# A change to a kernel

A Trainium2 kernel in Tile for eight cores. Each change is traced through the code before it is run; then its result is given, and at the end why.

## The kernel

This version passes the check below.

~~~python
import concourse.tile as tile
from concourse import mybir, bass
from concourse.libnrt import (PhysicalAddress, get_dma_mask_from_physical,
                              logical_to_physical_core_id)
from concourse.masks import make_identity
POOL = mybir.EngineType.Pool
GROUPS = [list(range(8))]
BF, F32 = mybir.dt.bfloat16, mybir.dt.float32
ACT = mybir.ActivationFunctionType
ALU = mybir.AluOpType
S = 196
F = 8 * S
EPS = 1e-5
N_ROOT = 2
N_PEER = (128 - N_ROOT) // 7
REST = N_PEER - N_ROOT
SLOTS = 5
NEAR, FAR = (1, 2, 3), (4, 5, 6, 7)
def input_shard_spec():
    return {}
def route(arm):
    rank = arm.logical % 8
    me = int(arm) % 128
    root = logical_to_physical_core_id(arm.logical - rank, arm.node_id_4)
    pa = PhysicalAddress.from_phys(root, node_id=arm.node_id_4)
    mask = 0 if rank == 0 else get_dma_mask_from_physical(me, root)
    return rank, mask, {"pid": pa.pnc, "routing_id": pa.rid}
def leaves(arm):
    me = int(arm) % 128
    to = []
    for r in range(1, 8):
        phys = logical_to_physical_core_id(arm.logical + r, arm.node_id_4)
        pa = PhysicalAddress.from_phys(phys, node_id=arm.node_id_4)
        mask = get_dma_mask_from_physical(me, phys)
        to.append((mask & -mask, {"pid": pa.pnc, "routing_id": pa.rid}))
    return to
def image_of(rank, n):
    return N_ROOT * rank + n if n < N_ROOT else REST * rank + 8 * N_ROOT - REST - N_ROOT + n
def kernel(tc, ins, outs):
    nc = tc.nc
    v, act, pe = nc.vector, nc.scalar, nc.tensor
    xv = ins["x"].rearrange("n (p k) h w -> n p (k h w)", k=8)
    ov = outs[0].rearrange("n (p k) h w -> n p (k h w)", k=8)
    w1, w2, w3 = (ins[f"L1_conv_w{i}"] for i in (1, 2, 3))
    from contextlib import ExitStack
    with ExitStack() as es:
        const = es.enter_context(tc.sbuf_pool(name="const", bufs=1))
        work = es.enter_context(tc.sbuf_pool(name="work", bufs=2))
        small = es.enter_context(tc.sbuf_pool(name="small", bufs=3))
        psum = es.enter_context(tc.psum_pool(name="psum", bufs=2))
        pid = nc.sync.partition_id()
        bases = nc.sync.snap(pid * N_ROOT), nc.sync.snap(pid * REST)
        near = [const.tile([128, 3, F], BF, name=f"near{b}") for b in range(SLOTS)]
        far = [const.tile([128, 4, F], BF, name=f"far{b}") for b in range(SLOTS)]
        w1n = const.tile([128, 2, 1024], BF, name="w1n")
        w2n = const.tile([128, 2, 256 * 9], BF, name="w2n")
        w3n = const.tile([128, 8, 256], BF, name="w3n")
        xb = [const.tile([128, F], BF, name=f"x{b}") for b in range(N_ROOT)]
        xt = {}
        def load(n):
            xt[n] = xb[n % N_ROOT]
            return dict(out=xt[n][:], in_=xv[bass.ds(image_of(0, n) + bases[n >= N_ROOT], 1)].rearrange("n p f -> p (n f)"))
        nc.sync.dma_start(**load(0))
        nc.scalar.dma_start(out=w1n[:], in_=w1.rearrange("(p j) c h w -> p j (c h w)", j=2))
        nc.sync.dma_start(out=w2n[:], in_=w2.rearrange("(p j) i h w -> p j (i h w)", j=2))
        nc.scalar.dma_start(out=w3n[:], in_=w3.rearrange("(p k) i h w -> p k (i h w)", k=8))
        nc.sync.dma_start(**load(1))
        inv, sh = {}, {}
        for i, k in ((1, 2), (2, 2), (3, 8)):
            raw = const.tile([128, 4, k], BF, name=f"bn{i}")
            for a, c in enumerate("gbmv"):
                nc.gpsimd.dma_start(out=raw[:, a], in_=ins[f"L1_conv_{c}{i}"].rearrange("(p k) -> p k", k=k))
            inv[i] = const.tile([128, k], F32, name=f"inv{i}")
            sh[i] = const.tile([128, k], F32, name=f"sh{i}")
            sd = const.tile([128, k], F32, name=f"sd{i}")
            v.tensor_scalar(out=sd[:], in0=raw[:, 3], scalar1=EPS, scalar2=None, op0=ALU.add)
            act.activation(out=sd[:], in_=sd[:], func=ACT.Sqrt)
            v.reciprocal(out=sd[:], in_=sd[:])
            v.tensor_tensor(out=inv[i][:], in0=sd[:], in1=raw[:, 0], op=ALU.mult)
            v.tensor_tensor(out=sd[:], in0=inv[i][:], in1=raw[:, 2], op=ALU.mult)
            v.tensor_tensor(out=sh[i][:], in0=raw[:, 1], in1=sd[:], op=ALU.subtract)
        eps = const.tile([128, 1], F32, name="eps")
        v.memset(eps[:], EPS)
        ident = const.tile([128, 128], BF, name="ident")
        make_identity(nc, ident[:])
        avg = const.tile([128, 128], F32, name="avg")
        v.tensor_copy(out=avg[:].rearrange("p (g f) -> p g f", f=4),
                      in_=ident[:].rearrange("p (g f) -> p g f", f=4)[:, :, 0:1].to_broadcast([128, 32, 4]))
        g4 = const.tile([128, 128], F32, name="g4")
        v.memset(g4[:], 0.25)
        nc.gpsimd.affine_select(out=g4[:].rearrange("p (g f) -> p g f", f=4), in_=g4[:].rearrange("p (g f) -> p g f", f=4),
                                pattern=[[-4, 32], [0, 4]], compare_op=ALU.is_ge, fill=0.0, base=0, channel_multiplier=1)
        nc.gpsimd.affine_select(out=g4[:].rearrange("p (g f) -> p g f", f=4), in_=g4[:].rearrange("p (g f) -> p g f", f=4),
                                pattern=[[4, 32], [0, 4]], compare_op=ALU.is_ge, fill=0.0, base=3, channel_multiplier=-1)
        pads = [const.tile([128, 2, 16, 16], BF, name=f"pad{b}") for b in range(3)]
        for p in pads:
            nc.gpsimd.memset(p[:], 0.0)
        w1t = const.tile([128, 8, 256], BF, name="w1t")
        w2t = const.tile([128, 2, 9, 256], BF, name="w2t")
        w3t = const.tile([128, 2, 1024], BF, name="w3t")
        def turn(dst, blocks, engine):
            ps = psum.tile([128, len(blocks), 128], BF, name="tp", tag="tp", bufs=1)
            for b, blk in enumerate(blocks):
                pe.transpose(ps[:, b], blk, ident[:])
            if engine is act:
                act.copy(out=dst, in_=ps[:])
            else:
                v.tensor_copy(out=dst, in_=ps[:])
        w1b = w1n[:].rearrange("p j (q k) -> p j k q", k=8)
        w2b = w2n[:].rearrange("p j (q i t) -> p j i t q", i=2, t=9)
        w3b = w3n[:].rearrange("p k (q j) -> p k j q", j=2)
        def turn_w1():
            for h in range(2):
                turn(w1t[:, 4 * h:4 * h + 4].rearrange("p k (j o) -> p (k j) o", j=2),
                     [w1b[:, j, k] for k in range(4 * h, 4 * h + 4) for j in range(2)], (act, v)[h])
        def turn_w2():
            for i in range(2):
                for t0 in (0, 3, 6):
                    turn(w2t[:, i, t0:t0 + 3].rearrange("p t (j o) -> p (t j) o", j=2),
                         [w2b[:, j, i, t] for t in range(t0, t0 + 3) for j in range(2)], (act, v)[(t0 // 3 + i) % 2])
        def turn_w3():
            for j in range(2):
                turn(w3t[:, j].rearrange("p (k o) -> p k o", k=8), [w3b[:, k, j] for k in range(8)], (act, v)[j])
        xn, xa, h2, ot = {}, {}, {}, {}
        def norm(n):
            x = xt[n]
            st = small.tile([128, 4, 6], F32, name="st")
            for c in range(4):
                v.bn_stats(out=st[:, c], in_=x[:, c * 392:(c + 1) * 392])
            mv = small.tile([128, 2], F32, name="mv")
            v.bn_aggr(out=mv[:], in_=st[:].rearrange("p c s -> p (c s)"))
            v.scalar_tensor_tensor(out=mv[:, 1:2], in0=mv[:, 0:1], scalar=mv[:, 0:1], in1=mv[:, 1:2],
                                   op0=ALU.mult, op1=ALU.add)
            ps = psum.tile([128, 2], F32, name="gs", tag="gs", bufs=1)
            pe.matmul(ps[:], g4[:], mv[:], start=True, stop=True)
            m = small.tile([128, 2], F32, name="m")
            v.tensor_copy(out=m[:], in_=ps[:])
            c = small.tile([128, 12], F32, name="c")
            nv, sd, a, w, s, A, nm, bn, B = (c[:, i:i + 1] for i in range(9))
            v.scalar_tensor_tensor(out=nv, in0=m[:, 0:1], scalar=m[:, 0:1], in1=m[:, 1:2], op0=ALU.mult, op1=ALU.subtract)
            v.tensor_scalar(out=nv, in0=nv, scalar1=0.0, scalar2=None, op0=ALU.min)
            v.tensor_scalar(out=nm, in0=m[:, 0:1], scalar1=-1.0, scalar2=None, op0=ALU.mult)
            act.activation(out=sd, in_=nv, func=ACT.Sqrt, scale=-1.0, bias=eps[:])
            v.reciprocal(out=a, in_=sd)
            v.tensor_scalar(out=a, in0=a, scalar1=1.0 / S, scalar2=1.0, op0=ALU.mult, op1=ALU.add)
            v.scalar_tensor_tensor(out=w, in0=nv, scalar=a, in1=a, op0=ALU.mult, op1=ALU.mult)
            act.activation(out=sd, in_=w, func=ACT.Sqrt, scale=-1.0, bias=eps[:])
            v.reciprocal(out=s, in_=sd)
            v.tensor_tensor(out=s, in0=s, in1=a, op=ALU.mult)
            v.tensor_tensor(out=bn, in0=s, in1=nm, op=ALU.mult)
            xn[n] = work.tile([128, 8, S], BF, name="xn")
            v.tensor_scalar(out=xn[n][:].rearrange("p k s -> p (k s)"), in0=x[:], scalar1=s, scalar2=bn, op0=ALU.mult, op1=ALU.add)
            v.tensor_tensor(out=A, in0=s, in1=a, op=ALU.add)
            v.scalar_tensor_tensor(out=B, in0=A, scalar=1.0, in1=nm, op0=ALU.subtract, op1=ALU.mult)
            xa[n] = work.tile([128, F], BF, name="xa", bufs=3)
            act.activation(out=xa[n][:], in_=x[:], func=ACT.Identity, scale=A, bias=B)
        def conv1(n):
            ps = psum.tile([128, 2, S], F32, name="c1", tag="c1", bufs=1)
            for j in range(2):
                for k in range(8):
                    pe.matmul(ps[:, j], w1t[:, k, j * 128:(j + 1) * 128], xn[n][:, k], start=k == 0, stop=k == 7)
            sq = work.tile([128, 2, S], BF, name="sq")
            act.activation(out=sq[:], in_=ps[:], func=ACT.Square, bias=1.0)
            for j in range(2):
                v.tensor_scalar(out=pads[n % 3][:, j, 1:15, 1:15], in0=sq[:, j].rearrange("p (h w) -> p h w", w=14),
                                scalar1=inv[1][:, j:j + 1], scalar2=sh[1][:, j:j + 1], op0=ALU.mult, op1=ALU.add)
        def conv2(n):
            ps = psum.tile([128, 2, S], F32, name="c2", tag="c2", bufs=1)
            for j in range(2):
                last = None
                for i in range(2):
                    for t in range(9):
                        dy, dx = divmod(t, 3)
                        pe.matmul(ps[:, j].rearrange("p (h w) -> p h w", w=14), w2t[:, i, t, j * 128:(j + 1) * 128],
                                  pads[n % 3][:, i, dy:dy + 14, dx:dx + 14],
                                  start=i == 0 and t == 0, stop=i == 1 and t == 8)
            sq = work.tile([128, 2, S], BF, name="sq2")
            act.activation(out=sq[:], in_=ps[:], func=ACT.Square, bias=1.0)
            h2[n] = work.tile([128, 2, S], BF, name="h2")
            for j in range(2):
                v.tensor_scalar(out=h2[n][:, j], in0=sq[:, j], scalar1=inv[2][:, j:j + 1], scalar2=sh[2][:, j:j + 1],
                                op0=ALU.mult, op1=ALU.add)
        def conv3(n):
            t = work.tile([128, 8, S], BF, name="t")
            for q in range(2):
                ps = psum.tile([128, 2, 512], F32, name="c3", tag="c3", bufs=2)
                for k4 in range(4):
                    k = q * 4 + k4
                    dst = ps[:, k4 // 2, (k4 % 2) * S:(k4 % 2 + 1) * S]
                    for j in range(2):
                        pe.matmul(dst, w3t[:, j, k * 128:(k + 1) * 128], h2[n][:, j], start=j == 0, stop=j == 1)
                act.activation(out=t[:, q * 4:q * 4 + 4].rearrange("p (b e) s -> p b (e s)", e=2),
                               in_=ps[:, :, 0:2 * S], func=ACT.Square, bias=1.0)
            for k in range(8):
                v.tensor_scalar(out=t[:, k], in0=t[:, k], scalar1=inv[3][:, k:k + 1], scalar2=sh[3][:, k:k + 1],
                                op0=ALU.mult, op1=ALU.add)
            ot[n] = work.tile([128, F], BF, name="ot", bufs=4)
            v.tensor_tensor(out=ot[n][:], in0=t[:].rearrange("p k s -> p (k s)"), in1=xa[n][:], op=ALU.add)
        with tc.collective(replica_groups=GROUPS, shared_outs=[l[:] for l in near + far], sems=3 * SLOTS) as cc:
            dn, df, free = (cc.sems[i * SLOTS:(i + 1) * SLOTS] for i in range(3))
            def send(n):
                b = n % SLOTS
                for arm in tc.SwitchCoreId([POOL], n=128):
                    rank, mask, dst = route(arm)
                    if rank == 0:
                        if n == 0:
                            cc.wait_entry_barrier(synchronizes=[])
                        if n >= SLOTS:
                            for m, d in leaves(arm):
                                cc.remote_sem_update(free[b], dma_engine_mask=m, release=[near[b][:], far[b][:]], **d)
                        cc.wait_inc(dn[b], 48, acquire=[near[b][:]])
                        cc.wait_inc(df[b], 32, acquire=[far[b][:]])
                        continue
                    if n >= SLOTS:
                        cc.wait_inc(free[b], 1, block_collective=True)
                    if rank in NEAR:
                        cc.remote_dma(near[b][:, rank - 1], ot[n][:], remote_sem=dn[b], dma_engine_mask=mask, **dst)
                    else:
                        cc.remote_dma(far[b][:, rank - 4], ot[n][:], remote_sem=df[b], dma_engine_mask=mask, **dst)
            def move(n, nxt):
                nxt = nxt if N_ROOT <= nxt < N_PEER else None
                ld = load(nxt) if nxt is not None else None
                with tc.If(pid == 0) as c:
                    if n is not None:
                        b = n % SLOTS
                        if n < N_ROOT:
                            nc.sync.dma_start(out=ov[image_of(0, n)], in_=ot[n][:])
                        for r in NEAR:
                            nc.sync.dma_start(out=ov[image_of(r, n)], in_=near[b][:, r - 1])
                        for r in FAR:
                            nc.sync.dma_start(out=ov[image_of(r, n)], in_=far[b][:, r - 4])
                if ld is not None:
                    with c.Else():
                        nc.sync.dma_start(**ld)
            norm(0)
            turn_w1()
            conv1(0)
            norm(1)
            turn_w2()
            move(None, 2)
            for i in range(N_PEER + 1):
                if i == 1:
                    turn_w3()
                if i + 1 < N_PEER:
                    conv1(i + 1)
                if i >= 1:
                    conv3(i - 1)
                    send(i - 1)
                if i < N_PEER:
                    conv2(i)
                if i + 2 < N_PEER:
                    norm(i + 2)
                move(i - 1 if i >= 1 else None, i + 3)
~~~

## The check

Each version is built for the chip and then run in the instruction-level simulator with its race detector on. The run must end, and the outputs must be finite and agree with the reference within bounds. A version can fail by a data race, a semaphore race, a deadlock, NaN or inf, wrong values, a read of memory that it has not written, or a refusal by the build. The simulator fills memory that was never written with NaN and refuses most reads of bytes that still belong to an earlier tile. Tile gives a tile its slot at its first write; tiles of one tag take their slots in the order in which the code first writes them, while other ready work may be reordered; a deadlock over slots is found when the kernel is built.

## Change 1, to the kernel above

~~~diff
--- before.py
+++ after.py
@@ -60,34 +60,23 @@
         def load(n):
             xt[n] = xb[n % N_ROOT]
             return dict(out=xt[n][:], in_=xv[bass.ds(image_of(0, n) + bases[n >= N_ROOT], 1)].rearrange("n p f -> p (n f)"))
-        nc.sync.dma_start(**load(0))
-        nc.scalar.dma_start(out=w1n[:], in_=w1.rearrange("(p j) c h w -> p j (c h w)", j=2))
-        nc.sync.dma_start(out=w2n[:], in_=w2.rearrange("(p j) i h w -> p j (i h w)", j=2))
-        nc.scalar.dma_start(out=w3n[:], in_=w3.rearrange("(p k) i h w -> p k (i h w)", k=8))
-        nc.sync.dma_start(**load(1))
-        inv, sh = {}, {}
-        for i, k in ((1, 2), (2, 2), (3, 8)):
-            raw = const.tile([128, 4, k], BF, name=f"bn{i}")
-            for a, c in enumerate("gbmv"):
-                nc.gpsimd.dma_start(out=raw[:, a], in_=ins[f"L1_conv_{c}{i}"].rearrange("(p k) -> p k", k=k))
-            inv[i] = const.tile([128, k], F32, name=f"inv{i}")
-            sh[i] = const.tile([128, k], F32, name=f"sh{i}")
-            sd = const.tile([128, k], F32, name=f"sd{i}")
-            v.tensor_scalar(out=sd[:], in0=raw[:, 3], scalar1=EPS, scalar2=None, op0=ALU.add)
-            act.activation(out=sd[:], in_=sd[:], func=ACT.Sqrt)
-            v.reciprocal(out=sd[:], in_=sd[:])
-            v.tensor_tensor(out=inv[i][:], in0=sd[:], in1=raw[:, 0], op=ALU.mult)
-            v.tensor_tensor(out=sd[:], in0=inv[i][:], in1=raw[:, 2], op=ALU.mult)
-            v.tensor_tensor(out=sh[i][:], in0=raw[:, 1], in1=sd[:], op=ALU.subtract)
+        ident = const.tile([128, 128], BF, name="ident")
+        make_identity(nc, ident[:])
+        warm = const.tile([128, 1], F32, name="warm")
         eps = const.tile([128, 1], F32, name="eps")
         v.memset(eps[:], EPS)
-        ident = const.tile([128, 128], BF, name="ident")
-        make_identity(nc, ident[:])
-        avg = const.tile([128, 128], F32, name="avg")
-        v.tensor_copy(out=avg[:].rearrange("p (g f) -> p g f", f=4),
-                      in_=ident[:].rearrange("p (g f) -> p g f", f=4)[:, :, 0:1].to_broadcast([128, 32, 4]))
+        raw = const.tile([128, 4, 12], BF, name="raw")
+        nc.sync.dma_start(**load(0))
+        act.dma_start(out=w1n[:], in_=w1.rearrange("(p j) c h w -> p j (c h w)", j=2))
+        act.activation(out=warm[:], in_=eps[:], func=ACT.Sqrt)
+        nc.sync.dma_start(out=w2n[:], in_=w2.rearrange("(p j) i h w -> p j (i h w)", j=2))
+        nc.sync.dma_start(**load(1))
+        nc.sync.dma_start(out=w3n[:], in_=w3.rearrange("(p k) i h w -> p k (i h w)", k=8))
+        for a, c in enumerate("vgmb"):
+            for i, k0, k in ((1, 0, 2), (2, 2, 2), (3, 4, 8)):
+                act.dma_start(out=raw[:, a, k0:k0 + k], in_=ins[f"L1_conv_{c}{i}"].rearrange("(p k) -> p k", k=k))
         g4 = const.tile([128, 128], F32, name="g4")
-        v.memset(g4[:], 0.25)
+        nc.gpsimd.memset(g4[:], 0.25)
         nc.gpsimd.affine_select(out=g4[:].rearrange("p (g f) -> p g f", f=4), in_=g4[:].rearrange("p (g f) -> p g f", f=4),
                                 pattern=[[-4, 32], [0, 4]], compare_op=ALU.is_ge, fill=0.0, base=0, channel_multiplier=1)
         nc.gpsimd.affine_select(out=g4[:].rearrange("p (g f) -> p g f", f=4), in_=g4[:].rearrange("p (g f) -> p g f", f=4),
@@ -95,17 +84,31 @@
         pads = [const.tile([128, 2, 16, 16], BF, name=f"pad{b}") for b in range(3)]
         for p in pads:
             nc.gpsimd.memset(p[:], 0.0)
+        inv_all = const.tile([128, 12], F32, name="inv_all")
+        sh_all = const.tile([128, 12], F32, name="sh_all")
+        inv3b = const.tile([128, 8, S], BF, name="inv3b")
+        inv = {1: inv_all[:, 0:2], 2: inv_all[:, 2:4], 3: inv_all[:, 4:12]}
+        sh = {1: sh_all[:, 0:2], 2: sh_all[:, 2:4], 3: sh_all[:, 4:12]}
+        def batch_norms():
+            sd = const.tile([128, 12], F32, name="sd")
+            act.activation(out=sd[:], in_=raw[:, 0], func=ACT.Sqrt, bias=eps[:])
+            v.reciprocal(out=sd[:], in_=sd[:])
+            v.tensor_tensor(out=inv_all[:], in0=sd[:], in1=raw[:, 1], op=ALU.mult)
+            v.tensor_tensor(out=sd[:], in0=inv_all[:], in1=raw[:, 2], op=ALU.mult)
+            v.tensor_tensor(out=sh_all[:], in0=raw[:, 3], in1=sd[:], op=ALU.subtract)
+            nc.gpsimd.tensor_copy(out=inv3b[:], in_=inv[3].rearrange("p (k o) -> p k o", o=1).to_broadcast([128, 8, S]))
         w1t = const.tile([128, 8, 256], BF, name="w1t")
         w2t = const.tile([128, 2, 9, 256], BF, name="w2t")
         w3t = const.tile([128, 2, 1024], BF, name="w3t")
         def turn(dst, blocks, engine):
-            ps = psum.tile([128, len(blocks), 128], BF, name="tp", tag="tp", bufs=1)
+            bank = psum.tile([128, 2, 512], F32, name="c3", tag="c3", bufs=2)
+            ps = bank[:].rearrange("p a b -> p (a b)").bitcast(BF)[:, :128 * len(blocks)].rearrange("p (b o) -> p b o", o=128)
             for b, blk in enumerate(blocks):
                 pe.transpose(ps[:, b], blk, ident[:])
             if engine is act:
-                act.copy(out=dst, in_=ps[:])
+                act.copy(out=dst, in_=ps)
             else:
-                v.tensor_copy(out=dst, in_=ps[:])
+                v.tensor_copy(out=dst, in_=ps)
         w1b = w1n[:].rearrange("p j (q k) -> p j k q", k=8)
         w2b = w2n[:].rearrange("p j (q i t) -> p j i t q", i=2, t=9)
         w3b = w3n[:].rearrange("p k (q j) -> p k j q", j=2)
@@ -121,7 +124,7 @@
         def turn_w3():
             for j in range(2):
                 turn(w3t[:, j].rearrange("p (k o) -> p k o", k=8), [w3b[:, k, j] for k in range(8)], (act, v)[j])
-        xn, xa, h2, ot = {}, {}, {}, {}
+        xn, xa, h2, ot, coef = {}, {}, {}, {}, {}
         def norm(n):
             x = xt[n]
             st = small.tile([128, 4, 6], F32, name="st")
@@ -135,8 +138,9 @@
             pe.matmul(ps[:], g4[:], mv[:], start=True, stop=True)
             m = small.tile([128, 2], F32, name="m")
             v.tensor_copy(out=m[:], in_=ps[:])
-            c = small.tile([128, 12], F32, name="c")
-            nv, sd, a, w, s, A, nm, bn, B = (c[:, i:i + 1] for i in range(9))
+            c = small.tile([128, 16], F32, name="c")
+            nv, sd, a, w, s, A, nm, bn = (c[:, i:i + 1] for i in range(8))
+            B = small.tile([128, 1], F32, name="B")[:]
             v.scalar_tensor_tensor(out=nv, in0=m[:, 0:1], scalar=m[:, 0:1], in1=m[:, 1:2], op0=ALU.mult, op1=ALU.subtract)
             v.tensor_scalar(out=nv, in0=nv, scalar1=0.0, scalar2=None, op0=ALU.min)
             v.tensor_scalar(out=nm, in0=m[:, 0:1], scalar1=-1.0, scalar2=None, op0=ALU.mult)
@@ -150,10 +154,17 @@
             v.tensor_tensor(out=bn, in0=s, in1=nm, op=ALU.mult)
             xn[n] = work.tile([128, 8, S], BF, name="xn")
             v.tensor_scalar(out=xn[n][:].rearrange("p k s -> p (k s)"), in0=x[:], scalar1=s, scalar2=bn, op0=ALU.mult, op1=ALU.add)
+            coef[n] = c, B
+        def resid(n):
+            x, (c, B) = xt[n], coef[n]
+            a, s, A, nm = (c[:, i:i + 1] for i in (2, 4, 5, 6))
             v.tensor_tensor(out=A, in0=s, in1=a, op=ALU.add)
             v.scalar_tensor_tensor(out=B, in0=A, scalar=1.0, in1=nm, op0=ALU.subtract, op1=ALU.mult)
+            v.tensor_scalar(out=c[:, 8:16], in0=sh[3], scalar1=B, scalar2=None, op0=ALU.add)
             xa[n] = work.tile([128, F], BF, name="xa", bufs=3)
-            act.activation(out=xa[n][:], in_=x[:], func=ACT.Identity, scale=A, bias=B)
+            for k in range(8):
+                act.activation(out=xa[n][:, k * S:(k + 1) * S], in_=x[:, k * S:(k + 1) * S], func=ACT.Identity,
+                               scale=A, bias=c[:, 8 + k:9 + k])
         def conv1(n):
             ps = psum.tile([128, 2, S], F32, name="c1", tag="c1", bufs=1)
             for j in range(2):
@@ -191,13 +202,12 @@
                         pe.matmul(dst, w3t[:, j, k * 128:(k + 1) * 128], h2[n][:, j], start=j == 0, stop=j == 1)
                 act.activation(out=t[:, q * 4:q * 4 + 4].rearrange("p (b e) s -> p b (e s)", e=2),
                                in_=ps[:, :, 0:2 * S], func=ACT.Square, bias=1.0)
-            for k in range(8):
-                v.tensor_scalar(out=t[:, k], in0=t[:, k], scalar1=inv[3][:, k:k + 1], scalar2=sh[3][:, k:k + 1],
-                                op0=ALU.mult, op1=ALU.add)
+            v.tensor_tensor(out=t[:], in0=t[:], in1=inv3b[:], op=ALU.mult)
             ot[n] = work.tile([128, F], BF, name="ot", bufs=4)
             v.tensor_tensor(out=ot[n][:], in0=t[:].rearrange("p k s -> p (k s)"), in1=xa[n][:], op=ALU.add)
-        with tc.collective(replica_groups=GROUPS, shared_outs=[l[:] for l in near + far], sems=3 * SLOTS) as cc:
+        with tc.collective(replica_groups=GROUPS, shared_outs=[l[:] for l in near + far], sems=3 * SLOTS + 1) as cc:
             dn, df, free = (cc.sems[i * SLOTS:(i + 1) * SLOTS] for i in range(3))
+            told = cc.sems[3 * SLOTS]
             def send(n):
                 b = n % SLOTS
                 for arm in tc.SwitchCoreId([POOL], n=128):
@@ -207,9 +217,12 @@
                             cc.wait_entry_barrier(synchronizes=[])
                         if n >= SLOTS:
                             for m, d in leaves(arm):
-                                cc.remote_sem_update(free[b], dma_engine_mask=m, release=[near[b][:], far[b][:]], **d)
+                                cc.remote_sem_update(free[b], dma_engine_mask=m, local_sem=told,
+                                                     release=[near[b][:], far[b][:]], **d)
                         cc.wait_inc(dn[b], 48, acquire=[near[b][:]])
                         cc.wait_inc(df[b], 32, acquire=[far[b][:]])
+                        if n == N_PEER - 1:
+                            cc.wait_inc(told, 7 * (N_PEER - SLOTS), block_collective=True)
                         continue
                     if n >= SLOTS:
                         cc.wait_inc(free[b], 1, block_collective=True)
@@ -234,20 +247,29 @@
                         nc.sync.dma_start(**ld)
             norm(0)
             turn_w1()
+            batch_norms()
             conv1(0)
+            turn_w2()
+            resid(0)
             norm(1)
-            turn_w2()
+            resid(1)
+            conv2(0)
+            turn_w3()
+            conv1(1)
             move(None, 2)
-            for i in range(N_PEER + 1):
-                if i == 1:
-                    turn_w3()
-                if i + 1 < N_PEER:
+            move(None, 3)
+            for i in range(1, N_PEER + 1):
+                if i > 1 and i < N_PEER - 1:
                     conv1(i + 1)
-                if i >= 1:
-                    conv3(i - 1)
-                    send(i - 1)
+                conv3(i - 1)
+                send(i - 1)
                 if i < N_PEER:
                     conv2(i)
+                if i == 1:
+                    norm(2)
+                    resid(2)
+                    conv1(2)
                 if i + 2 < N_PEER:
                     norm(i + 2)
-                move(i - 1 if i >= 1 else None, i + 3)
+                    resid(i + 2)
+                move(i - 1, i + 3)
~~~

### Trace

1. The diff in order.
   - Setup: `ident`, `eps` move up, `warm` is new, one `raw` [128,4,12] replaces three. `w3n` moves to the sync queue, and the norm-parameter loads move from gpsimd to `act`. `avg` goes, and gpsimd fills `g4`.
   - `batch_norms` is new, with `inv_all`, `sh_all`, `inv3b`. `inv` and `sh` become views.
   - `turn` uses tag `c3` through a BF bitcast; tag `tp` goes.
   - `norm` is split into `norm` and `resid`. `c` widens to 16 and `B` becomes its own tile. The residual takes eight activations.
   - `conv3` has one multiply by `inv3b`.
   - One more semaphore, `told`, enters `remote_sem_update` and a last wait.
   - The prologue and loop order change.

2. Batch-norm arithmetic. `"vgmb"` puts variance at row 0, scale at 1, mean at 2, shift at 3. `batch_norms` takes `Sqrt` of row 0 with bias `eps`, the reciprocal, times row 1 for `inv_all`, times row 2, and row 3 minus that. This is the removed formula. Columns 0:2, 2:4, 4:12 match the loads (0,2), (2,2), (4,8), so all 48 columns are written. `eps` is filled by `v.memset` before both of its new readers.

3. Can the `act` queue carry these loads? The Trainium skill says a DMA that casts needs GpSimd, and the old loads were on gpsimd. The input dtype is not printed. The weights and `x` already go to BF tiles from sync and scalar without a cast, which indicates bf16 inputs. The parameters' own dtype is not shown, so a small doubt stays.

4. `turn` in `c3`. The tile is 2×512 fp32, two banks. The BF view has 2048 elements; eight blocks take 1024 elements, or 2048 bytes, exactly the first bank; six take 1536 bytes. Each block is a unit-step even run, which the Trainium skill's PSUM page gives as the form where a 2-byte transpose lands correctly. The copies read only the written blocks. Later `conv3` groups begin with `start=j == 0`, so no accumulation bit is inherited. Banks: `c3` 4, `gs` 1, `c1` 1, `c2` 1, total 7 of 8.

5. Does a `c3` slot cycle arise? Writes come as turn_w1 (2 tiles), turn_w2 (6), turn_w3 (2), then `conv3`. Each turn tile is emptied by a copy into a const tile, which needs no other slot. No cycle forms.

6. Columns of `c`. In `norm`: nv 0, sd 1, a 2, w 3, s 4, A 5, nm 6, bn 7. `resid` takes (2, 4, 5, 6) as a, s, A, nm, which agrees. `B` is written by `scalar_tensor_tensor` before its use as `scalar1`. Columns 8:16 become `sh[3] + B` before the activations read `8 + k`. `sh_all` is written in `batch_norms()`, called before the first `resid(0)`. Every `resid(n)` follows `norm(n)` before the next `norm`, so three buffers hold.

7. Input buffers. `xb` has two. Could `load(2)` overwrite `xb[0]` while `resid(0)` still needs it? `move(None, 2)` and `move(None, 3)` are both written after `resid(0)` and `resid(1)`, so Tile orders the loads behind those reads. At i=1, `resid(2)` and `resid(3)` precede `move(0, 4)`, which loads `xb[0]`. At i=2, `resid(4)` precedes `move(1, 5)` into `xb[1]`, whose last reader was `resid(3)`. At i=15, `resid(17)` is the last, and `move(14, 18)` drops the load. The suspicion does not survive.

8. Is each stage run once? conv1: 0, 1 in the prologue, 2 at i=1, then 3..17 for i=2..16. conv2: 0 in the prologue, 1..17 in the loop. conv3 and send: 0..17. norm and resid: 0, 1, 2, then 3..17. All 18 images are covered.

9. Work slots. `xa` has three: at i=1 `conv3(0)` frees image 0 before `resid(2)` and `resid(3)`, leaving 1, 2, 3. `xn` has two: `xn[3]` follows conv1(2) in code, and conv1(3) precedes norm(4). `h2`, `t` and `ot` keep their order. `pads[0]` is rewritten by conv1(3) after conv2(0); fine.

10. `conv3` values. Before: bf16(t·inv + sh) + xa. Now: bf16(t·inv3b) + bf16(A·x + B + sh). The algebra is equal. The extra cost is rounding `inv3b` to bf16, about 0.2–0.4 percent on that term, comparable with the roundings already there. The tolerance is unprinted. `inv3b` is written by a GpSimd copy from SBUF to SBUF, legal since PSUM is not involved, and `conv3(0)` comes later.

11. `told`. The index is 15 and `sems` is 16. The root issues seven updates for each n from 5 to 17: 13 × 7 = 91. The wait at n = 17 is for 7 × (18 − 5) = 91 and stands after the last updates. Each mask is `mask & -mask`, one engine, and the receiver waits for 1 on `free[b]`, so one unit per update is consistent; the 48 on `dn` is three senders of 16. Could a subset meet the wait? No: at one unit each, only all 91 reach it. The local completion does not depend on a later instruction of any peer. How `local_sem` counts is not printed; the one-engine mask is the evidence.

12. Space. Growth is `inv3b` 3136 bytes plus less than 1 KiB, minus `avg` 512. Large tiles come to about 158 KB const plus 39 KB work, near 197,000 of about 212,800 bytes; room remains.

13. Weighing. No read precedes its writer, no slot order cycles, and the semaphore count closes at 91. The riskiest new access is the reload of `xb[0]`, closed by `move(None, 2)` standing after `resid(0)`. Residual doubts are the unprinted count of `local_sem`, the parameter dtype on the `act` queue, and the bf16 `inv3b`. The forecast is a pass.

Verdict before the run: it passes the check (chance of passing: 79 in 100).

### Result

The version passed the check.

## Why change 1 passed

A near version read memory that it had not written, or went out of bounds:

~~~text
concourse.bass_interp.WorkerFailure: Worker process crashed during simulation: 1 (exit code 1), 2 (exit code 1), 3 (exit code 1), 4 (exit code 1), 5 (exit code 1), 6 (exit code 1), 7 (exit code 1), 8 (exit code 1)
Worker 1 raised RuntimeError: Attempt to read data for sbuf tensor sh_all_161 (id: 30) accessed memory that's uninitialized
(The other workers' errors are in this exception's `raised`, and on stderr.)
~~~

From that version to this one:

~~~diff
--- before.py
+++ after.py
@@ -125,5 +125,5 @@
             for j in range(2):
                 turn(w3t[:, j].rearrange("p (k o) -> p k o", k=8), [w3b[:, k, j] for k in range(8)], (act, v)[j])
-        xn, xa, h2, ot = {}, {}, {}, {}
+        xn, xa, h2, ot, coef = {}, {}, {}, {}, {}
         def norm(n):
             x = xt[n]
@@ -155,4 +155,8 @@
             xn[n] = work.tile([128, 8, S], BF, name="xn")
             v.tensor_scalar(out=xn[n][:].rearrange("p k s -> p (k s)"), in0=x[:], scalar1=s, scalar2=bn, op0=ALU.mult, op1=ALU.add)
+            coef[n] = c, B
+        def resid(n):
+            x, (c, B) = xt[n], coef[n]
+            a, s, A, nm = (c[:, i:i + 1] for i in (2, 4, 5, 6))
             v.tensor_tensor(out=A, in0=s, in1=a, op=ALU.add)
             v.scalar_tensor_tensor(out=B, in0=A, scalar=1.0, in1=nm, op0=ALU.subtract, op1=ALU.mult)
@@ -244,8 +248,10 @@
             norm(0)
             turn_w1()
+            batch_norms()
             conv1(0)
-            batch_norms()
             turn_w2()
+            resid(0)
             norm(1)
+            resid(1)
             conv2(0)
             turn_w3()
@@ -262,6 +268,8 @@
                 if i == 1:
                     norm(2)
+                    resid(2)
                     conv1(2)
                 if i + 2 < N_PEER:
                     norm(i + 2)
+                    resid(i + 2)
                 move(i - 1, i + 3)
~~~

The place most easily broken is the read of `sh[3]` that `resid` now makes. `v.tensor_scalar(out=c[:, 8:16], in0=sh[3], ...)` needs `sh_all`, and the only writer is `batch_norms()`, through `v.tensor_tensor(out=sh_all[:], ...)`.

In the near version that read sat inside `norm`, and `norm(0)` was written before `batch_norms()`. `conv1(0)`, which reads `sh[1]` and `inv[1]`, was also written before it. Its message is a read of `sh_all` that is uninitialized. The message names no instruction; the read in `norm(0)` is likely the one, since it comes first in the code.

Two differences close it. `resid` takes the `sh[3]` read out of `norm`, and `batch_norms()` now stands before `conv1(0)` and `resid(0)`. The rule comes from the message and the code: Tile can order a read behind a write only if the write is already in the code.

The other new risks hold. `move(None, 2)` stands after `resid(0)`, so `xb[0]` is reloaded after its last read. `told` expects 7 × 13 = 91, the number of updates the root issues. The tag `c3` takes 4 PSUM banks and the total is 7 of 8.

The trace in hindsight. Step 6 decided it: `sh_all` is written in `batch_norms()`, "called before the first `resid(0)`", which is the order the near version broke. The same order for `conv1(0)`, which reads `inv[1]` and `sh[1]`, was not traced; step 13 gave the `xb[0]` reload as the riskiest access instead.



Steps 3, 10 and 11 rested on unprinted matters: the parameter dtype, the tolerance and how `local_sem` counts. The pass settles all three for this check. A chip is not run.

To carry over. When a change folds a constant into an earlier stage or gathers setup into a function called later, find the first call that reads each gathered tile and check that the writing call stands before it in the code.
